# A change to a kernel

A Trainium2 kernel in raw Bass. Each change is traced through the code before it is run; then its result is given, and at the end why.

## The inputs

From the reference program:

~~~python
kernel_name = 'mk_hybrid_d2_jaxref_r4_5d9b63'
~~~

The reference program's inputs, by name, type and shape:

~~~text
L0_attn_a_x: float32 [8, 512, 256]
L0_attn_a_W_q: float32 [256, 256]
L0_attn_a_W_k: float32 [256, 256]
L0_attn_a_W_v: float32 [256, 256]
L0_attn_a_W_o: float32 [256, 256]
L0_attn_a_W_down_kv: float32 [256, 64]
L0_attn_a_W_up_k: float32 [64, 256]
L0_attn_a_W_up_v: float32 [64, 256]
L0_attn_b_Wqkv: float32 [256, 768]
L0_attn_b_Wo: float32 [256, 256]
L0_ffn_Wg: float32 [256, 256]
L0_ffn_bg: float32 [256]
L0_ffn_We: float32 [8, 256, 256]
L0_ffn_be: float32 [8, 256]
L1_attn_a_qkv_w: float32 [768, 256]
L1_attn_a_out_w: float32 [256, 256]
L1_attn_a_out_b: float32 [256]
L1_attn_b_w_dk: float32 [256, 128]
L1_attn_b_b_dk: float32 [128]
L1_attn_b_w_dv: float32 [256, 128]
L1_attn_b_b_dv: float32 [128]
L1_attn_b_w_uk: float32 [128, 256]
L1_attn_b_b_uk: float32 [256]
L1_attn_b_w_uv: float32 [128, 256]
L1_attn_b_b_uv: float32 [256]
L1_attn_b_w_o: float32 [256, 256]
L1_attn_b_b_o: float32 [256]
L1_ffn_Wr: float32 [256, 8]
L1_ffn_W1: float32 [8, 256, 1024]
L1_ffn_W2: float32 [8, 1024, 256]
~~~

## The kernel

This version passes the check below. Parts that the changes do not touch are left out, as marked.

~~~python
from contextlib import ExitStack
import numpy as np
import concourse.bass as bass
from concourse import mybir
F32, BF16 = mybir.dt.float32, mybir.dt.bfloat16
I32, U32 = mybir.dt.int32, mybir.dt.uint32
ALU, ACT, AX = mybir.AluOpType, mybir.ActivationFunctionType, mybir.AxisListType
P = 128
NB, S, D = 8, 512, 256
H, HD = 16, 16
E = 8
F = 1024
# ... lines 13 to 15 left out
def apart(eng, value, held):
    if isinstance(value, int):
        return value
    value = eng.to_reg(value)
    eng.wait_ge(held, 16)
    return value
# ... lines 22 to 33 left out
    slot, back, weight = (g[n][:, t0:t0 + nt] for n in ("slot", "back", "weight"))
    te, wg, bg, nmr, loaded = g["te"][half], g["wg"], g["bg"], g["nmr"], g["gate_loaded"]
# ... lines 36 to 38 left out
        def sb(name, shape, dt):
            return ctx.enter_context(nc.sbuf_tensor(f"{g['layer']}r{half}_{name}", shape, dt))
        def sem(name):
            return nc.alloc_semaphore(f"{g['layer']}r{half}_{name}")
        psT = ctx.enter_context(nc.psum_tensor(f"{g['layer']}r{half}_turned", [P, 2, S], F32))
        psL = ctx.enter_context(nc.psum_tensor(f"{g['layer']}r{half}_logits", [P, 2, LP, 2, D], F32))
        psR = ctx.enter_context(nc.psum_tensor(f"{g['layer']}r{half}_ranks", [P, nt, E], F32))
        psC = ctx.enter_context(nc.psum_tensor(f"{g['layer']}r{half}_totals", [P, nt, E], F32))
# ... lines 47 to 52 left out
            first = sb("first", [P, nt], U32)
# ... lines 54 to 135 left out
            def normalise(q):
                if capacity:
                    return
                for t in range(4):
                    i = q * 4 + t
                    act.activation(XN[:, i + t0, :], X[:, i + t0, :], ACT.Identity, bias=nmr[:, bass.ds(i + t0, 1)],
                                   scale=RSTD[:, 0, bass.ds(i + t0, 1)]).then_inc(xn_ready, 1)
# ... lines 143 to 182 left out
            def normalise(q):
                if not capacity:
                    return
                for t in range(4):
                    i = t0 + q * 4 + t
                    dve.tensor_scalar(XN[:, i, :], X[:, i, :], MV[:, i, 0:1], RSTD[:, 0, bass.ds(i, 1)],
                                      ALU.subtract, ALU.mult).then_inc(xn_ready, 1)
# ... lines 190 to 295 left out
def experts_small(nc, g, half, alongside):
    te, we, be, xe, ye = g["te"][half], g["we"], g["be"], g["xe"][half], g["ye"][half]
    RING = 8
    with ExitStack() as ctx:
        def sb(name, shape, dt):
            return ctx.enter_context(nc.sbuf_tensor(f"{g['layer']}x{half}_{name}", shape, dt))
        def sem(name):
            return nc.alloc_semaphore(f"{g['layer']}x{half}_{name}")
        psT = ctx.enter_context(nc.psum_tensor(f"{g['layer']}x{half}_turned", [P, 2, S], F32))
        psY = ctx.enter_context(nc.psum_tensor(f"{g['layer']}x{half}_results", [P, 2, S], F32))
# ... lines 306 to 312 left out
        def tile_experts(engine, b):
            _, at = nc.values_load_multi_w_load_instructions(te[0:1, bass.ds(b * RING, RING)], engines=[engine], min_val=0,
# ... lines 315 to 339 left out
        def _(pe):
# ... lines 341 to 356 left out
            def ring(b, more):
                at = tile_experts(mybir.EngineType.PE, b)
# ... lines 359 to 384 left out
        def _(dve):
# ... lines 386 to 391 left out
            def ring(b):
                at = tile_experts(mybir.EngineType.DVE, b)
# ... lines 394 to 401 left out
        st = ctx.enter_context(nc.sbuf_tensor(f"{g['layer']}s_st", [P, 4, 6], F32))
        relu_done, added, bns_done = (nc.alloc_semaphore(f"{g['layer']}s_{n}") for n in ("relu_done", "added", "bns_done"))
# ... lines 404 to 427 left out
def experts_large(nc, g, ins, last_layer):
# ... lines 429 to 431 left out
    with ExitStack() as ctx:
        def sb(name, shape, dt):
            return ctx.enter_context(nc.sbuf_tensor(f"{g['layer']}x_{name}", shape, dt))
        def sem(name):
            return nc.alloc_semaphore(f"{g['layer']}x_{name}")
        psT = ctx.enter_context(nc.psum_tensor(f"{g['layer']}x_turned", [P, 2, S], F32))
        psH = ctx.enter_context(nc.psum_tensor(f"{g['layer']}x_inner", [P, 3, S], F32))
        psY = ctx.enter_context(nc.psum_tensor(f"{g['layer']}x_results", [P, 2, S], F32))
# ... lines 440 to 493 left out
        def _(pe):
# ... lines 495 to 526 left out
            def pair(j, more):
# ... lines 528 to 539 left out
        def _(act):
# ... lines 541 to 553 left out
            def pair(j, more):
# ... lines 555 to 564 left out
        def _(dve):
# ... lines 566 to 579 left out
            def pair(j):
# ... lines 581 to 599 left out
def global_tensors(nc, ctx):
    def sb(name, shape, dt):
        return ctx.enter_context(nc.sbuf_tensor(name, shape, dt))
    g = {"X": sb("X", [P, NT, D], F32), "MV": sb("MV", [P, NT, 2], F32), "RSTD": sb("RSTD", [P, 2, NT], F32),
         "ident": sb("ident_sb", [P, P], F32), "identb": sb("identb", [P, P], BF16), "eps": sb("eps", [P, 1], F32),
         "before": sb("before", [P, P], BF16), "ones": sb("ones", [P, P], BF16),
         "con_sb": sb("con_sb", [P, CON_WIDTH], F32),
         "cleared": nc.alloc_semaphore("cleared"),
         "xe": [nc.dram_tensor(f"dispatched{h}", [HALF_SLOTS, D], F32, kind="Internal").ap() for h in range(2)],
         "ye": [nc.dram_tensor(f"results{h}", [HALF_SLOTS, D], F32, kind="Internal").ap() for h in range(2)],
         "cap_xe": nc.dram_tensor("cap_dispatched", [CAP_SLOTS, D], F32, kind="Internal").ap(),
         "cap_ye": nc.dram_tensor("cap_results", [CAP_SLOTS + 1, D], F32, kind="Internal").ap()}
# ... lines 612 to 624 left out
def routed_layer(nc, g, ins, capacity, last_layer=False):
    with ExitStack() as ctx:
        def sb(name, shape, dt):
            return ctx.enter_context(nc.sbuf_tensor(f"{g['layer']}_{name}", shape, dt))
        g = dict(g, XN=sb("XN", [P, NT, D], F32), slot=sb("slot", [P, NT], I32), back=sb("back", [P, NT], I32),
# ... lines 630 to 632 left out
                 gate_loaded=nc.alloc_semaphore(f"{g['layer']}_gate_loaded"))
        scattered = [nc.alloc_semaphore(f"{g['layer']}_scattered{h}") for h in range(2)]
        first, second = range(HALF_TILES), range(HALF_TILES, NT)
# ... lines 636 to 647 left out
        loaded = nc.alloc_semaphore(f"{g['layer']}_weights_loaded")
        gathered_early = nc.alloc_semaphore(f"{g['layer']}_gathered_early")
        gathered = [nc.alloc_semaphore(f"{g['layer']}_gathered{i}") for i in range(8)]
# ... lines 651 to 676 left out
def prepare(nc, g, w, folded):
# ... lines 678 to 682 left out
    with ExitStack() as ctx:
        X, MV = g["X"], g["MV"]
        before = ctx.enter_context(nc.sbuf_tensor("before_f", [P, P], F32))
# ... lines 686 to 689 left out
        kb = ctx.enter_context(nc.sbuf_tensor("fold_kb", [P, 2], F32))
# ... lines 691 to 694 left out
        def sem(name):
            return nc.alloc_semaphore(f"fold_{name}")
        loaded = {n: sem(f"{n}_loaded") for n in ("a", "c", "d")}
# ... lines 698 to 773 left out
        def _(dve):
# ... lines 775 to 782 left out
            dve.tensor_tensor(vb[:, :], psF[:, 0, 2:4], t["buv"][:, :], ALU.add).then_inc(bias_done, 1)
            dve.tensor_tensor(kb[:, :], psF[:, 0, 0:2], t["buk"][:, :], ALU.add).then_inc(bias_done, 1)
            dve.wait_ge(bias_done, 2)
            dve.tensor_copy(vbw[:, :, :], vb[:, :].unsqueeze(2).to_broadcast([P, 2, P])).then_inc(bias_done, 1)
            dve.wait_ge(xb_ready, 1)
            dve.tensor_tensor(xb[:, :], psF[:, 7, 0:D], t["bo"][:, :], ALU.add).then_inc(bias_done, 1)
            dve.wait_ge(con_loaded, 48)
            dve.tensor_copy(g["identb"][:, :], g["ident"][:, :])
            dve.tensor_copy(g["before"][:, :], before[:, :])
def mha_layer(nc, g, ins, decay, scale, project_q, biased, aside=()):
    X, MV, RSTD = g["X"], g["MV"], g["RSTD"]
    ident, identb = g["ident"], g["identb"]
# ... lines 795 to 832 stand in the diff
    PREV = ["OT3", "aT0", "aT1", "Wo0", "Wo1"]
    assert USES == sorted(USES) and {n for _, n in USES} == {*PRO, *PREV, "OT0", "OT1", "OT2", "mT0", "mT1", "mT2", "mT3"}
    MID = [n for _, n in USES]
# ... lines 836 to 842 stand in the diff
        if tag == "first":
            return len(ORDER["pre"])
        if tag == "post":
            return base("last", NB - 1) + len(ORDER["last"])
        return (b - 1) * len(MID) + (len(ORDER["pre"]) + len(ORDER["first"]))
    def use(tag, b, name):
        return base(tag, b) + ORDER[tag].index(name)
# ... lines 850 to 858 left out
    with ExitStack() as ctx:
        def sb(name, shape, dt):
            return ctx.enter_context(nc.sbuf_tensor(f"{g['layer']}_{name}", shape, dt))
        def sem(name):
            return nc.alloc_semaphore(f"{g['layer']}_{name}")
        psA = ctx.enter_context(nc.psum_tensor(f"{g['layer']}_scores_q", [P, 3, S], F32))
        psB = ctx.enter_context(nc.psum_tensor(f"{g['layer']}_scores_k", [P, 2, S], F32))
        psO = ctx.enter_context(nc.psum_tensor(f"{g['layer']}_out_heads", [P, S], F32))
        psM = ctx.enter_context(nc.psum_tensor(f"{g['layer']}_work", [P, 2, S], F32))
        wk, wv, wo = (sb(n, [P, 2, D], F32) for n in ("wk", "wv", "wo"))
# ... lines 869 to 876 stand in the diff
        Vraw, Vaug = sb("Vraw", [P, 4, D], F32), sb("Vaug", [P, 4, H, 32], F32)
        mx, mr = sb("mx", [P, 2, 4, 4], F32), sb("mr", [P, 4, 4], F32)
        mp, mT = sb("mp", [P, 4, 3, 4], BF16), sb("mT", [12, S], BF16)
# ... lines 880 to 883 left out
        if decay:
            tab = sb("tab", [P, 2, S], F32)
# ... lines 886 to 888 left out
        else:
            tab = sb("tab", [P, 2, S], F32)
            sh = sb("sh", [P, 2, S], F32)
# ... lines 892 to 898 stand in the diff
        ones_set = sem("ones_set")
        root, rstd_done = sem("root"), sem("rstd_done")
        xn_ready = sem("xn_ready")
        xbias_done = sem("xbias_done")
        m_ready = sem("work_ready")
# ... lines 904 to 911 stand in the diff
        b_ready, exp_done = sem("b_ready"), sem("exp_done")
        e_ready, e_exp, sel_done = sem("e_ready"), sem("e_exp"), sem("sel_done")
        vaug_done, pv_done, o_taken = sem("vaug_done"), sem("pv_done"), sem("o_taken")
# ... lines 915 to 917 left out
        tiles = {"wq": wq, "wk": wk, "wv": wv, "wo": wo, "tab": tab}
        if decay:
            tiles["corr"] = corr
# ... lines 921 to 972 stand in the diff
                for v in range(NV):
# ... lines 974 to 1017 stand in the diff
        def _(pe):
            def work(tag, b, nb, name):
                m, before = bank(tag, b, name), emptied(tag, b, name) - 1
                if not (isinstance(before, int) and before == 0):
                    pe.wait_ge(m_taken[m], before)
                kind, n = name[:-1], int(name[-1])
                if name in ("k0", "aT0", "Wo0"):
                    first, second = {"k0": ("xT0", "xT1"), "aT0": ("OT3", "OT3"), "Wo0": ("aT0", "aT1")}[name]
                    if bank(tag, b, first) not in (m, bank(tag, b, second)):
                        pe.wait_ge(m_taken[bank(tag, b, first)], emptied(tag, b, first))
                    if bank(tag, b, second) != m:
                        pe.wait_ge(m_taken[bank(tag, b, second)], emptied(tag, b, second))
                if kind == "xT":
                    pe.wait_ge(xn_ready, (nb + 1) * XN)
                    for t in range(4):
                        src = xn[:, t, n * P:(n + 1) * P]
# ... lines 1034 to 1057 left out
                elif kind == "Wo":
                    for t in range(2):
                        for c in range(2):
                            tok = (2 * n + t) * P
                            last = pe.matmul(psM[:, m, t * D:(t + 1) * D], attnT[:, c, tok:tok + P], wo[:, c, :],
                                             start=(c == 0), stop=(c == 1))
                last.then_inc(m_ready, 1)
# ... lines 1065 to 1071 stand in the diff
                hh = 4 * (grp % 2) + h
                pe.matmul(psA[:, A_BANK[k], :], QS[0:96, 0, c, hh, qt * P:(qt + 1) * P],
                          KS[0:96, NV - 1, c, hh, :], start=True, stop=True).then_inc(a_ready, 1)
            def exp_scores(b, s):
                grp, kt, h = s // 16, s // 4 % 4, s % 4
# ... lines 1077 to 1092 left out
                if decay and h == 3:
                    kk = s // 4
# ... lines 1095 to 1100 left out
                    last.then_inc(e_ready, 1)
            def value_sums(b, kk):
                grp, kt = kk // 4, kk % 4
                if kk == 0:
                    pe.wait_ge(vaug_done, b + 1)
                if kt == 0 and not (isinstance(b, int) and b * 4 + grp < 1):
                    pe.wait_ge(o_taken, b * 4 + grp)
                pe.wait_ge(sel_done if decay else exp_done, (b * 16 + (kk + 1)) * (2 if decay else 4))
                if decay and kt:
                    for h in range(4):
                        pe.matmul(psO[32 * h:32 * h + 32, kt * P:(kt + 1) * P], Vaug[:, kt, 4 * grp + h, :],
# ... lines 1112 to 1118 stand in the diff
                                         low[:, kk % 2, h, :], start=False, stop=False)
                last.then_inc(pv_done, 1)
            for name in ORDER["pre"][:-1]:
                if name in ("k0", "q0", "v0"):
                    pe.wait_ge(loaded_by[f"w{name[0]}"], 16)
                work("pre", 0, 0, name)
# ... lines 1125 to 1131 left out
            pe.wait_ge(ones_set, 1 + NV)
            pe.wait_ge(loaded_by["wo"], 16)
            def body(tag, b):
                for s in range(64):
                    grp, o = divmod(s, 16)
                    exp_scores(b, s)
                    if o % 4 == PV_AT:
                        if s > PV_AT:
                            value_sums(b, s // 4 - 1)
                        elif tag != "first":
                            value_sums(b - 1, 15)
                    for ahead, of, a in groups(s, tag, A_AT):
                        max_scores(b + ahead, of, a)
                    for at, name in USES:
                        if at == s and name in ORDER[tag]:
# ... lines 1147 to 1153 stand in the diff
            for name in ORDER["post"]:
                work("post", NB, NB - 1, name)
        @block.scalar
        def _(act):
            act.activation(RSTD[:, 1, :], MV[:, :, 1], ACT.Sqrt, bias=g["eps"][:, :]).then_inc(root, 1)
            act.activation(warm[:, :], g["eps"][:, :], ACT.Exp)
            if biased:
                act.wait_ge(loaded_by["kb"], 16)
            def take(tag, b, nb, name):
                act.wait_ge(m_ready, use(tag, b, name) + 1)
                kind, n, m = name[:-1], int(name[-1]), bank(tag, b, name)
                if kind == "xT":
                    if not project_q and not (isinstance(nb, int) and nb == 0):
# ... lines 1167 to 1180 stand in the diff
                    ins_ = act.copy(Vraw[:, 2 * n:2 * n + 2, :].rearrange("p t d -> p (t d)"), psM[:, m, :])
                elif kind == "mT":
                    grp = nb * 4 + n
                    if not (isinstance(grp, int) and grp == 0):
                        act.wait_ge(rows_loaded, grp * (16 * ROW_DMAS))
                    ins_ = act.copy(mT[:, :], psM[:, m, :].bitcast(BF16)[0:12, 0:S])
                else:
                    ins_ = act.copy(attnT[:, n, :], psM[:, m, :])
                ins_.then_inc(m_taken[m], 1)
# ... lines 1190 to 1196 stand in the diff
                if v == 0 and f"{o}{c}" in PRO:
                    take("pre", 0, 0, f"{o}{c}")
                if i:
                    middle_part(0, i - 1)
            middle_part(0, NCH - 1)
            for name in ("v0", "v1", "mT0"):
                take("pre", 0, 0, name)
            def take_heads(b, grp):
                act.wait_ge(pv_done, b * 16 + (4 * grp + 4))
                n = b * 4 + grp
                act.copy(Osb[:, :], psO[:, :]).then_inc(o_taken, 1)
            def body(tag, b):
                for s in range(64):
# ... lines 1210 to 1218 stand in the diff
                        if not (isinstance(b, int) and b * 16 + kk < 2):
                            act.wait_ge(pv_done, b * 16 + (kk - 1))
                        act.activation(low[:, kk % 2, :, :].rearrange("p h q -> p (h q)"), psA[:, 2, :], ACT.Exp,
                                       scale=scale).then_inc(e_exp, 1)
                    if o == PV_AT + 1:
                        if grp:
                            take_heads(b, grp - 1)
                        elif tag != "first":
                            take_heads(b - 1, 3)
                    for at, name in USES:
                        if at + 1 == s and name in ORDER[tag] and name in BY_ACT:
                            nb = b - 1 if name in PREV else b + 1 if name in PRO + ["mT0"] else b
                            take(tag, b, nb, name)
                    if tag != "last":
                        for j in range(NCH):
# ... lines 1234 to 1240 stand in the diff
            for name in ("aT0", "aT1"):
                take("post", NB, NB - 1, name)
        @block.vector
        def _(dve):
# ... lines 1245 to 1247 left out
            def normalise(nb, t):
                i = nb * 4 + t
                if project_q:
                    dve.tensor_scalar(xn[:, t, :], X[:, i, :], MV[:, i, 0:1], RSTD[:, 0, bass.ds(i, 1)],
                                      ALU.subtract, ALU.mult).then_inc(xn_ready, 1)
                    return
                for c in range(2):
                    half = slice(c * P, (c + 1) * P)
                    dve.tensor_scalar(xn[:, t, half].rearrange("p (a y h) -> p h y a", a=8, y=2),
                                      X[:, i, half].rearrange("p (h y a) -> p h y a", y=2, a=8), MV[:, i, 0:1],
                                      RSTD[:, 0, bass.ds(i, 1)], ALU.subtract, ALU.mult).then_inc(xn_ready, 1)
# ... lines 1259 to 1265 stand in the diff
                cnt = nb * NCH + (j - 1)
                if not (isinstance(cnt, int) and cnt <= 0):
                    dve.wait_ge(r1_done, apart(dve, cnt, loaded))
                if decay:
                    dve.tensor_tensor(fc[:, j % 2, :], src, tab[:, v, :], ALU.mult).then_inc(rot_done, 1)
# ... lines 1271 to 1283 stand in the diff
                if a == 0 and not (isinstance(nb, int) and nb * 4 + grp < 2):
                    dve.wait_ge(ms_done, apart(dve, nb * 16 + 4 * (grp - 1), loaded))
                qt, h = divmod(a, 4)
                if decay:
                    if not (isinstance(nb, int) and nb * 64 + k < 2):
                        dve.wait_ge(a_done, apart(dve, nb * 64 + (k - 1), loaded))
# ... lines 1290 to 1293 left out
            def split_maxima(tag, b, nb, grp):
                n = nb * 4 + grp
                dve.wait_ge(a_done, (n + 1) * NAG)
# ... lines 1297 to 1328 left out
            def add_out(tag, b, nb, name):
                j = int(name[-1])
                n, m = use(tag, b, name), bank(tag, b, name)
                dve.wait_ge(m_ready, n + 1)
# ... lines 1333 to 1336 left out
                dve.tensor_tensor(xs, xs, psM[:, m, :].rearrange("p (t d) -> p t d", t=2), ALU.add).then_inc(m_taken[m], 1)
                dve.wait_ge(m_taken[m], apart(dve, emptied(tag, b, name), loaded))
                for t in range(2):
                    dve.bn_stats(st[:, t, :], X[:, i + t, :]).then_inc(bns_done, 1)
                dve.wait_ge(bns_done, apart(dve, nb * 4 + (2 * j + 2), loaded))
                for t in range(2):
                    dve.bn_aggr(mv[:, t, :], st[:, t, :]).then_inc(agg_done, 1)
                dve.wait_ge(agg_done, nb * 4 + (2 * j + 2))
                dve.tensor_copy(MV[:, bass.ds(i, 2), :], mv[:, :, :])
# ... lines 1346 to 1359 stand in the diff
                maxima(0, 0, a)
            split_maxima("pre", 0, 0, 0)
            for g in (1, 2):
# ... lines 1363 to 1375 stand in the diff
                        maxima(b + ahead, of, a)
                    for ahead, of, a in groups(s, tag, SPLIT_AT):
                        split_maxima(tag, b, b + ahead, of)
                    for at, name in USES:
                        if at + 1 == s and name in ORDER[tag] and name not in BY_ACT:
                            nb = b - 1 if name in PREV else b
                            (normalise_heads if name[:2] == "OT" else add_out)(tag, b, nb, name)
                    if tag != "last":
# ... lines 1384 to 1395 stand in the diff
        def _(pool):
            for v in range(NV):
                nc.gpsimd.memset(KS[96:99, v, :, :, :], 1.0).then_inc(ones_set, 1)
                pool.wait_ge(ones_set, v + 1)
            nc.gpsimd.memset(Vaug[:, :, :, 16:32], 1.0).then_inc(ones_set, 1)
            pool.wait_ge(ones_set, NV + 1)
            pool.wait_ge(loaded_by["xb" if biased else "tab"], 16)
            def add_bias(nb):
                pool.wait_ge(xn_ready, (nb + 1) * XN)
                xs = X[:, bass.ds(nb * 4, 4), :]
                nc.gpsimd.tensor_tensor(xs, xs, xb[:, :].unsqueeze(1).to_broadcast([P, 4, D]), ALU.add).then_inc(
                    xbias_done, 1)
# ... lines 1408 to 1414 stand in the diff
                lo = low[:, kk % 2, :, :]
                nc.gpsimd.affine_select(out=lo, in_=lo, compare_op=ALU.is_ge, fill=0.0, base=-1,
                                        pattern=[[0, 4], [1, P]], channel_multiplier=-1).then_inc(sel_done, 1)
            if biased:
                add_bias(0)
            def body(tag, b):
                for s in range(64):
                    if decay and s % 4 == 3:
                        select(b, s // 4)
                    if tag == "first" and s % 4 == 0 and ASIDE_FROM <= s < ASIDE_FROM + 4 * len(aside):
                        aside[(s - ASIDE_FROM) // 4](pool)
# ... lines 1426 to 1439 stand in the diff
    X, MV, RSTD, ident = g["X"], g["MV"], g["RSTD"], g["ident"]
    scale = 1.0 / D ** 0.5
    WI = 6
    with ExitStack() as ctx:
        def sb(name, shape):
            return ctx.enter_context(nc.sbuf_tensor(f"{g['layer']}_{name}", shape, F32))
        def ps(name, shape):
            return ctx.enter_context(nc.psum_tensor(f"{g['layer']}_{name}", shape, F32))
        def sem(name):
            return nc.alloc_semaphore(f"{g['layer']}_{name}")
# ... lines 1450 to 1458 left out
        loaded, root, rstd_done = sem("loaded"), sem("root"), sem("rstd_done")
# ... lines 1460 to 1525 left out
            def body(b, p, last=False):
                def ahead(i):
                    if not last:
                        work(b + 1, 1 - p, i)
                ahead(0)
                turn(b, 0)
                ahead(1)
                values(b, p, 0)
                scores(b, p, 2)
                turn(b, 1)
                ahead(2)
                values(b, p, 1)
                scores(b, p, 3)
                turn(b, 2)
                ahead(3)
                values(b, p, 2)
                ahead(4)
                turn(b, 3)
                ahead(5)
                if not last:
                    scores(b + 1, 1 - p, 0)
                values(b, p, 3)
                if not last:
                    scores(b + 1, 1 - p, 1)
# ... lines 1550 to 1557 left out
        def _(act):
            act.activation(RSTD[:, 1, :], MV[:, :, 1], ACT.Sqrt, bias=g["eps"][:, :]).then_inc(root, 1)
            def take(b, p, i):
                act.wait_ge(w_ready, b * WI + (i + 1))
                src = psW[:, i % 2, :]
# ... lines 1563 to 1594 left out
            def body(b, p, last=False):
                def ahead(i):
                    if not last:
                        take(b + 1, 1 - p, i)
                ahead(0)
                take_probs(b, 0)
                ahead(1)
                exps(b, 2)
                take_probs(b, 1)
                ahead(2)
                exps(b, 3)
                take_probs(b, 2)
                ahead(3)
                ahead(4)
                take_probs(b, 3)
                ahead(5)
                if not last:
                    exps(b + 1, 0)
                    exps(b + 1, 1)
# ... lines 1614 to 1621 left out
        def _(dve):
# ... lines 1623 to 1626 left out
            def normalise(b, p):
                if not (isinstance(b, int) and b < 2):
                    dve.wait_ge(w_ready, b * WI - 10)
                for t in range(4):
                    i = b * 4 + t
                    dve.tensor_scalar(xn[:, p, t, :], X[:, i, :], MV[:, i, 0:1], RSTD[:, 0, bass.ds(i, 1)],
                                      ALU.subtract, ALU.mult).then_inc(xn_ready, 1)
# ... lines 1634 to 1664 left out
            def body(b, p, more=True, last=False):
                maximum(b, 2)
                add_out(b, 0)
                maximum(b, 3)
                if more:
                    normalise(b + 2, p)
                add_out(b, 1)
                add_out(b, 2)
                if not last:
                    maximum(b + 1, 0)
                    maximum(b + 1, 1)
                add_out(b, 3)
# ... lines 1677 to 1693 left out
def hybrid_stack(nc, w, out):
    with ExitStack() as ctx:
        g = global_tensors(nc, ctx)
        folded = {n: nc.dram_tensor(f"folded_{n}", s, F32, kind="Internal").ap() for n, s in FOLDED.items()}
        experts_a = {"wg": w["gate_a"], "bg": w["gate_bias"], "we": w["we"], "be": w["be"]}
        experts_b = {"wg": w["gate_b"], "w1": w["w1"], "w2": w["w2"], "out": out}
        decay = {"load": [("wk", folded["a_wk"]), ("tab", w["decay_tab"]), ("wq", w["a_wq"]), ("wv", folded["a_wv"]),
# ... lines 1701 to 1730 left out
def tables():
# ... lines 1732 to 1737 left out
    decay = np.broadcast_to(np.stack([np.exp(.01 * (i - S / 2)), np.exp(-.01 * (i - S / 2))]), (P, 2, S))
# ... lines 1739 to 1784 left out
~~~

## The check

Each version is built for the chip and then run in the instruction-level simulator with its race detector on. The run must end, and the outputs must be finite and agree with the reference within bounds. A version can fail by a data race, a semaphore race, a deadlock, NaN or inf, wrong values, a read of memory that it has not written, or a refusal by the build. The simulator fills memory that was never written with NaN and refuses most reads of bytes that still belong to an earlier tile.

## Change 1, to the kernel above

~~~diff
--- before.py
+++ after.py
@@ -795,38 +795,35 @@
     NV = 2 if decay else 1
     NCH = 4 * NV
     NAG = 16
+    SPAN, SPLIT_BEFORE = (-26, -11), -10
     if decay:
-        MAXIMA_SPAN = [(-20, -9), (-22, -13), (-20, -9), (-21, -11)]
-        SPLIT_BEFORE, PV_AT, THIRD_AT = -9, 3, 1
-        USES = [(6, "OT3"), (7, "xT0"), (8, "xT1"), (10, "mT1"), (11, "aT0"), (12, "k0"), (13, "k1"), (15, "aT1"),
-                (16, "q0"), (19, "q1"), (21, "OT0"), (23, "Wo0"), (23, "Wo1"), (24, "v0"), (26, "mT2"), (28, "v1"),
-                (40, "OT1"), (41, "mT3"), (54, "OT2"), (58, "mT0")]
-        ROTATE_AT, FIRST_AT = [12, 13, 16, 17, 20, 21, 24, 25], [13, 14, 17, 18, 20, 21, 25, 26]
-        MIDDLE_AT = [15, 16, 19, 20, 21, 24, 28, 28]
+        PV_AT = 3
+        USES = [(0, "xT0"), (1, "xT1"), (3, "k0"), (5, "q0"), (7, "OT3"), (8, "mT1"), (10, "aT0"), (11, "k1"), (13, "q1"),
+                (14, "aT1"), (17, "Wo0"), (18, "Wo1"), (22, "OT0"), (24, "mT2"), (26, "v0"), (28, "v1"), (38, "OT1"),
+                (40, "mT3"), (54, "OT2"), (56, "mT0")]
+        ROTATE_AT, MIDDLE_AT = [6, 7, 10, 15, 18, 21, 25, 28], [11, 14, 17, 21, 24, 27, 31, 34]
     elif project_q:
-        MAXIMA_SPAN = [(-20, -9), (-24, -9), (-24, -12), (-21, -8)]
-        SPLIT_BEFORE, PV_AT, THIRD_AT = -8, 2, 1
-        USES = [(4, "OT3"), (5, "xT0"), (6, "xT1"), (7, "aT0"), (8, "k0"), (10, "mT1"), (12, "k1"), (13, "aT1"),
-                (14, "q0"), (16, "Wo0"), (17, "q1"), (19, "Wo1"), (20, "OT0"), (25, "v0"), (26, "mT2"), (28, "v1"),
-                (36, "OT1"), (42, "mT3"), (55, "OT2"), (58, "mT0")]
-        ROTATE_AT, FIRST_AT = [10, 13, 17, 24], [15, 19, 25, 27]
-        MIDDLE_AT = [17, 20, 28, 29]
+        PV_AT = 2
+        USES = [(0, "xT0"), (1, "xT1"), (3, "k0"), (5, "q0"), (6, "OT3"), (8, "mT1"), (10, "aT0"), (11, "k1"), (13, "q1"),
+                (14, "aT1"), (17, "Wo0"), (19, "Wo1"), (21, "OT0"), (24, "mT2"), (26, "v0"), (28, "v1"), (37, "OT1"),
+                (40, "mT3"), (53, "OT2"), (56, "mT0")]
+        ROTATE_AT, MIDDLE_AT = [6, 8, 14, 17], [13, 19, 25, 31]
     else:
-        MAXIMA_SPAN = [(-20, -9), (-24, -9), (-24, -11), (-21, -9)]
-        SPLIT_BEFORE, PV_AT, THIRD_AT = -9, 2, 2
-        USES = [(4, "OT3"), (5, "xT0"), (6, "xT1"), (7, "aT0"), (8, "k0"), (10, "mT1"), (11, "k1"), (13, "aT1"),
-                (16, "Wo0"), (19, "Wo1"), (20, "OT0"), (25, "v0"), (26, "mT2"), (28, "v1"), (36, "OT1"), (42, "mT3"),
-                (55, "OT2"), (57, "mT0")]
-        ROTATE_AT, FIRST_AT = [10, 13, 19, 24], [15, 19, 25, 27]
-        MIDDLE_AT = [17, 20, 29, 30]
-    A_AT = [[first + (last - first) * a // 15 for a in range(NAG)] for first, last in MAXIMA_SPAN]
+        PV_AT = 2
+        USES = [(0, "xT0"), (1, "xT1"), (3, "k0"), (6, "OT3"), (8, "mT1"), (10, "aT0"), (11, "k1"), (14, "aT1"),
+                (17, "Wo0"), (19, "Wo1"), (21, "OT0"), (24, "mT2"), (26, "v0"), (28, "v1"), (37, "OT1"), (40, "mT3"),
+                (53, "OT2"), (56, "mT0")]
+        ROTATE_AT, MIDDLE_AT = [6, 7, 14, 15], [13, 19, 25, 31]
+    assert SPAN[1] - SPAN[0] == NAG - 1
+    A_AT = [[SPAN[0] + a for a in range(NAG)]] * 4
+    NORMALISE_AT = 56
     SPLIT_AT = [[SPLIT_BEFORE]] * 4
     ASIDE_FROM = 32
     A_RING = 2 if decay else 3
     A_BANK = [a % A_RING for a in range(63)] + [1]
     A_LAST = [max(i for i in range(-64, a) if A_BANK[i % 64] == A_BANK[a]) for a in range(64)]
     ROW_DMAS = 3 * NV
-    PSLOTS = 4 if decay else 2
+    PSLOTS = 3 if decay else 2
     XN = 4 if project_q else 8
     KQ = ["k0", "k1"] + (["q0", "q1"] if project_q else [])
     PRO = ["xT0", "xT1"] + KQ + ["v0", "v1"]
@@ -836,7 +833,9 @@
     ORDER = {"pre": PRO + ["mT0"], "first": [n for n in MID if n not in PREV], "mid": MID,
              "last": [n for n in MID if n not in PRO + ["mT0"]], "post": PREV}
     BY_ACT = PRO + ["mT0", "mT1", "mT2", "mT3", "aT0", "aT1"]
-    CHAINS = [(o, c, v) for o in "kq" for c in range(2) for v in range(NV)]
+    CHAINS = [(o, c, v) for c in range(2) for o in "kq" for v in range(NV)]
+    HALF_CHAINS = NCH // 2
+    RING = 3 if decay else 4
     def base(tag, b):
         if tag == "pre":
             return 0
@@ -869,8 +868,8 @@
         wq = sb("wq", [P, 2, D], F32) if project_q else None
         xn, xnT = sb("xn", [P, 4, D], F32), sb("xnT", [P, 2, S], F32)
         f, fc = sb("f", [P, 2, S], F32), sb("fc", [P, 2, S], F32)
-        rr = sb("rr", [P, 2, S], F32)
-        parts = sb("parts", [P, 2, 3, S], BF16)
+        rr = sb("rr", [P, RING, S], F32)
+        parts = sb("parts", [P, RING, 3, S], BF16)
         QS = sb("QS", [99, NV, 2, 8, S], BF16)
         KS = sb("KS", [99, NV, 2, 8, S], BF16)
         probs = sb("probs", [P, PSLOTS, 4, S], F32)
@@ -892,7 +891,7 @@
         if biased:
             kb = sb("kb", [P, 2], F32)
             xb = sb("xb", [P, D], F32)
-        scr = nc.dram_tensor(f"{g['layer']}_parts_dram", [2, NV, 2, 3, P, S], BF16, kind="Internal").ap()
+        scr = nc.dram_tensor(f"{g['layer']}_parts_dram", [NB * 2 * NV * 2 * 3, P, S], BF16, kind="Internal").ap()
         loaded_by = {name: sem(f"{name}_loaded") for name, _ in ins["load"]}
         loaded = loaded_by["wk"]
         folded = sem("folded")
@@ -904,8 +903,8 @@
         m_taken = [sem(f"work_taken{i}") for i in range(2)]
         rot_done, sin_done, sum_done = sem("rot_done"), sem("sin_done"), sem("sum_done")
         p0_done, r1_done, p1_done, p2_done = (sem(n) for n in ("p0_done", "r1_done", "p1_done", "p2_done"))
-        scr_written = [sem(f"scr_written{i}") for i in range(2)]
-        half_loaded = [sem(f"half_loaded{i}") for i in range(2)]
+        scr_written = [sem(f"scr_written{i}") for i in range(RING)]
+        grp_loaded = [sem(f"group_loaded{i}") for i in range(4)]
         a_ready, a_done = sem("a_ready"), sem("a_done")
         ms_done = sem("max_split")
         rows_loaded = sem("rows_loaded")
@@ -921,52 +920,62 @@
         if biased:
             tiles["kb"], tiles["xb"] = kb, xb
         def wait_parts(eng, nb, j):
-            cnt = nb * (16 * NCH // 2) + 16 * (j // 2)
-            if not (isinstance(cnt, int) and cnt == 0):
-                eng.wait_ge(scr_written[j % 2], cnt)
-        def rotary_sums(eng, nb, pair):
-            for j in (pair, pair + 1) if not decay else ():
-                eng.wait_ge(rot_done, nb * 8 + (2 * j + 2))
-                eng.tensor_tensor(sh[:, j % 2, :], sh[:, j % 2, :], tab[:, 1, :], ALU.mult).then_inc(sin_done, 1)
-                eng.wait_ge(sin_done, nb * NCH + (j + 1))
-                eng.tensor_tensor(fc[:, j % 2, :], fc[:, j % 2, :], sh[:, j % 2, :], ALU.add).then_inc(sum_done, 1)
-        def leave_first(eng, nb, pair):
-            for j in (pair, pair + 1):
-                eng.wait_ge(p0_done, nb * NCH + (j + 1))
-                eng.tensor_tensor(rr[:, j % 2, :], fc[:, j % 2, :], parts[:, j % 2, 0, :], ALU.subtract).then_inc(r1_done, 1)
-        def leave_second(eng, nb, pair):
-            for j in (pair, pair + 1):
-                eng.wait_ge(p1_done, nb * NCH + (j + 1))
-                eng.tensor_tensor(parts[:, j % 2, 2, :], rr[:, j % 2, :], parts[:, j % 2, 1, :],
-                                  ALU.subtract).then_inc(p2_done, 1)
+            n = nb * NCH + j
+            if n >= RING:
+                eng.wait_ge(scr_written[n % RING], 16 * (n // RING))
+        def rotary_sums(eng, nb, j):
+            if decay:
+                return
+            eng.wait_ge(rot_done, nb * 8 + (2 * j + 2))
+            eng.tensor_tensor(sh[:, j % 2, :], sh[:, j % 2, :], tab[:, 1, :], ALU.mult).then_inc(sin_done, 1)
+            eng.wait_ge(sin_done, nb * NCH + (j + 1))
+            eng.tensor_tensor(fc[:, j % 2, :], fc[:, j % 2, :], sh[:, j % 2, :], ALU.add).then_inc(sum_done, 1)
+        def first_part(eng, nb, j):
+            if decay:
+                eng.wait_ge(rot_done, nb * 8 + (j + 1))
+            else:
+                eng.wait_ge(sum_done, nb * NCH + (j + 1))
+            wait_parts(eng, nb, j)
+            eng.tensor_copy(parts[:, (nb * NCH + j) % RING, 0, :], fc[:, j % 2, :]).then_inc(p0_done, 1)
+            eng.wait_ge(p0_done, nb * NCH + (j + 1))
+            eng.tensor_tensor(rr[:, (nb * NCH + j) % RING, :], fc[:, j % 2, :], parts[:, (nb * NCH + j) % RING, 0, :], ALU.subtract).then_inc(r1_done, 1)
+        def last_part(eng, nb, j):
+            eng.wait_ge(p1_done, nb * NCH + (j + 1))
+            eng.tensor_tensor(parts[:, (nb * NCH + j) % RING, 2, :], rr[:, (nb * NCH + j) % RING, :], parts[:, (nb * NCH + j) % RING, 1, :],
+                              ALU.subtract).then_inc(p2_done, 1)
         block = ctx.enter_context(nc.Block())
         @block.sync
         def _(sp):
             for name, src in ins["load"]:
                 sp.dma_start(tiles[name][:], src).then_inc(loaded_by[name], 16)
+            def part_of(nb, o, c, v):
+                return (((nb * 2 + "kq".index(o)) * NV + v) * 2 + c) * 3
             def write_parts(nb, j):
                 o, c, v = CHAINS[j]
                 sp.wait_ge(p2_done, nb * NCH + (j + 1))
-                sp.dma_start(scr["kq".index(o), v, c].rearrange("s p t -> p s t"), parts[:, j % 2, :, :]).then_inc(
-                    scr_written[j % 2], 16)
-            def load_keys(c):
+                sp.dma_start(scr[bass.ds(part_of(nb, o, c, v), 3)].rearrange("s p t -> p s t"), parts[:, (nb * NCH + j) % RING, :, :]).then_inc(
+                    scr_written[(nb * NCH + j) % RING], 16)
+            def load_group(nb, grp):
+                c, h0 = grp // 2, 4 * (grp % 2)
+                if not (isinstance(nb, int) and nb == 0):
+                    sp.wait_ge(b_ready, apart(sp, nb * 64 + (16 * grp - 48), loaded))
+                    if decay:
+                        sp.wait_ge(e_ready, nb * 16 + (4 * grp - 12))
+                for n in range(nb * NCH + c * HALF_CHAINS, nb * NCH + (c + 1) * HALF_CHAINS):
+                    sp.wait_ge(scr_written[n % RING], 16 * (n // RING + 1))
                 for v in range(NV):
                     for at, n in ((0, 3), (48, 2), (80, 1)):
-                        dst = KS[at:at + 16 * n, v, c, :, :].rearrange("p h t -> p (h t)")
-                        src = scr[0, v, c][0:n].rearrange("s (d h) t -> (s d) (h t)", d=16)
-                        sp.dma_start(dst, src).then_inc(half_loaded[c], 16)
-            def load_queries(c):
+                        dst = KS[at:at + 16 * n, v, c, h0:h0 + 4, :].rearrange("p h t -> p (h t)")
+                        src = scr[bass.ds(part_of(nb, "k", c, v), n)].rearrange("s (d h) t -> s d h t", d=16)
+                        src = src[:, :, h0:h0 + 4, :].rearrange("s d h t -> (s d) (h t)")
+                        sp.dma_start(dst, src).then_inc(grp_loaded[grp], 16)
                 for v in range(NV):
                     for part, (at, n) in enumerate(((0, 3), (48, 2), (80, 1))):
-                        dst = QS[at:at + 16 * n, v, c, :, :].rearrange("p h t -> p (h t)")
-                        one = scr[1, v, c][part].rearrange("(d h) t -> d (h t)", d=16)
-                        src = bass.AP(one.tensor, one.offset, [[0, n]] + [list(x) for x in one.ap])
-                        sp.dma_start(dst, src if n > 1 else one).then_inc(half_loaded[c], 16)
-            def load_half(nb, c):
-                for n in range(2):
-                    sp.wait_ge(scr_written[n], (nb + 1) * (16 * NCH // 2))
-                load_keys(c)
-                load_queries(c)
+                        dst = QS[at:at + 16 * n, v, c, h0:h0 + 4, :].rearrange("p h t -> p (h t)")
+                        one = scr[bass.ds(part_of(nb, "q", c, v) + part, 1)].rearrange("s (d h) t -> (s d) h t", d=16)
+                        one = one[:, h0:h0 + 4, :].rearrange("d h t -> d (h t)")
+                        src = one.unsqueeze(0).to_broadcast([n, 16, 4 * S]) if n > 1 else one
+                        sp.dma_start(dst, src).then_inc(grp_loaded[grp], 16)
             def max_rows(tag, b, nb, grp):
                 sp.wait_ge(m_taken[bank(tag, b, f"mT{grp}")], emptied(tag, b, f"mT{grp}"))
                 c, h0 = grp // 2, 4 * (grp % 2)
@@ -974,44 +983,32 @@
                     for s in range(3):
                         sp.dma_start(QS[96 + s:97 + s, v, c, h0:h0 + 4, :], mT[4 * s:4 * s + 4, :]).then_inc(
                             rows_loaded, 16)
-            for j in range(NCH // 2):
-                write_parts(0, j)
-            for n in range(2):
-                sp.wait_ge(scr_written[n], 16 * NCH // 4)
-            load_keys(0)
-            for j in range(NCH // 2, NCH):
-                write_parts(0, j)
-            for n in range(2):
-                sp.wait_ge(scr_written[n], 16 * NCH // 2)
-            load_queries(0)
+            for c in range(2):
+                for j in range(c * HALF_CHAINS, (c + 1) * HALF_CHAINS):
+                    write_parts(0, j)
+                load_group(0, 2 * c)
+                load_group(0, 2 * c + 1)
             max_rows("pre", 0, 0, 0)
             def body(tag, b):
                 if tag != "first":
-                    sp.wait_ge(b_ready, apart(sp, b * 64, loaded))
-                    if decay:
-                        sp.wait_ge(e_ready, b * 16)
-                load_half(b, 1)
+                    load_group(b, 3)
+                max_rows(tag, b, b, 1)
                 if tag == "last":
-                    for grp in (1, 2, 3):
-                        max_rows(tag, b, b, grp)
+                    max_rows(tag, b, b, 2)
+                    max_rows(tag, b, b, 3)
                     return
-                max_rows(tag, b, b, 1)
-                for c in range(2):
-                    sp.wait_ge(half_loaded[c], (b + 1) * (16 * 6 * NV))
-                cut = 6 if decay else 2
-                for j in range(cut):
+                for j in range(HALF_CHAINS):
                     write_parts(b + 1, j)
+                load_group(b + 1, 0)
                 max_rows(tag, b, b, 2)
-                for j in range(cut, NCH):
+                for j in range(HALF_CHAINS, NCH):
                     write_parts(b + 1, j)
-                sp.wait_ge(b_ready, apart(sp, b * 64 + 32, loaded))
-                if decay:
-                    sp.wait_ge(e_ready, b * 16 + 8)
-                load_half(b + 1, 0)
+                load_group(b + 1, 1)
                 max_rows(tag, b, b, 3)
+                load_group(b + 1, 2)
                 max_rows(tag, b, b + 1, 0)
             body("first", 0)
-            with sp.Fori(1, NB - 1) as b:
+            for b in range(1, NB - 1):
                 body("mid", b)
             body("last", NB - 1)
         @block.tensor
@@ -1065,7 +1062,7 @@
             def max_scores(nb, grp, a):
                 k = grp * NAG + a
                 if a == 0:
-                    pe.wait_ge(half_loaded[grp // 2], (nb + 1) * (16 * 6 * NV))
+                    pe.wait_ge(grp_loaded[grp], (nb + 1) * (16 * 6 * NV))
                 if not (isinstance(nb, int) and nb * 64 + A_LAST[k] < 0):
                     pe.wait_ge(a_done, nb * 64 + (A_LAST[k] + 1))
                 c, (qt, h) = grp // 2, divmod(a, 4)
@@ -1112,7 +1109,7 @@
                                   low[:, kk % 2, h, :], start=False, stop=False)
                 for h in range(4):
                     last = pe.matmul(psO[32 * h:32 * h + 32, :], Vaug[:, kt, 4 * grp + h, :],
-                                     probs[:, kk % PSLOTS, h, :], start=(kt == 0), stop=(kt == 3))
+                                     probs[:, (b * 16 + kk) % PSLOTS, h, :], start=(kt == 0), stop=(kt == 3))
                 if decay and not kt:
                     for h in range(4):
                         last = pe.matmul(psO[32 * h:32 * h + 32, 0:P], Vaug[:, kt, 4 * grp + h, :],
@@ -1147,7 +1144,7 @@
                             nb = b - 1 if name in PREV else b + 1 if name in PRO + ["mT0"] else b
                             work(tag, b, nb, name)
             body("first", 0)
-            with pe.Fori(1, NB - 1) as b:
+            for b in range(1, NB - 1):
                 body("mid", b)
             body("last", NB - 1)
             value_sums(NB - 1, 15)
@@ -1167,14 +1164,14 @@
                         act.wait_ge(rot_done, nb * 8)
                     ins_ = act.copy(xnT[:, n, :], psM[:, m, :])
                 elif kind in "kq":
-                    u = 2 * (kind == "q") + n
-                    cnt = nb * 8 + (2 * u - 2)
+                    cnt = nb * 8 + (4 * n + 2 * (kind == "q") - 2 if project_q else 4 * n - 6)
                     if not (isinstance(cnt, int) and cnt <= 0):
                         act.wait_ge(rot_done, cnt)
+                    slot = int(kind == "q") if project_q else n
                     if biased:
-                        ins_ = act.activation(f[:, n, :], psM[:, m, :], ACT.Identity, bias=kb[:, n:n + 1])
+                        ins_ = act.activation(f[:, slot, :], psM[:, m, :], ACT.Identity, bias=kb[:, n:n + 1])
                     else:
-                        ins_ = act.copy(f[:, n, :], psM[:, m, :])
+                        ins_ = act.copy(f[:, slot, :], psM[:, m, :])
                 elif kind == "v":
                     if not (isinstance(nb, int) and nb == 0):
                         act.wait_ge(vaug_done, nb)
@@ -1190,7 +1187,7 @@
             def middle_part(nb, j):
                 act.wait_ge(r1_done, nb * NCH + (j + 1))
                 wait_parts(act, nb, j)
-                act.copy(parts[:, j % 2, 1, :], rr[:, j % 2, :]).then_inc(p1_done, 1)
+                act.copy(parts[:, (nb * NCH + j) % RING, 1, :], rr[:, (nb * NCH + j) % RING, :]).then_inc(p1_done, 1)
             for name in ORDER["pre"][:2]:
                 take("pre", 0, 0, name)
             for i, (o, c, v) in enumerate(CHAINS):
@@ -1210,9 +1207,9 @@
                     grp, o = divmod(s, 16)
                     kk, h = s // 4, s % 4
                     if h == 0 and not (isinstance(b, int) and b * 16 + kk < PSLOTS):
-                        act.wait_ge(pv_done, b * 16 + (kk - PSLOTS + 1))
+                        act.wait_ge(pv_done, b * 16 + kk - PSLOTS + 1)
                     act.wait_ge(b_ready, b * 64 + (s + 1))
-                    act.activation(probs[:, kk % PSLOTS, h, :], psB[:, s % 2, :], ACT.Exp, scale=scale).then_inc(
+                    act.activation(probs[:, (b * 16 + kk) % PSLOTS, h, :], psB[:, s % 2, :], ACT.Exp, scale=scale).then_inc(
                         exp_done, 1)
                     if decay and h == 3:
                         act.wait_ge(e_ready, b * 16 + (kk + 1))
@@ -1234,7 +1231,7 @@
                             if MIDDLE_AT[j] == s:
                                 middle_part(b + 1, j)
             body("first", 0)
-            with act.Fori(1, NB - 1) as b:
+            for b in range(1, NB - 1):
                 body("mid", b)
             body("last", NB - 1)
             take_heads(NB - 1, 3)
@@ -1259,7 +1256,7 @@
             def rotate(tag, b, nb, j):
                 o, c, v = CHAINS[j]
                 if project_q or o == "k":
-                    of, src = f"{o}{c}", f[:, c, :]
+                    of, src = f"{o}{c}", f[:, int(o == "q") if project_q else c, :]
                 else:
                     of, src = f"xT{c}", xnT[:, c, :]
                 dve.wait_ge(m_taken[bank(tag, b, of)], apart(dve, emptied(tag, b, of), loaded))
@@ -1271,13 +1268,6 @@
                 else:
                     dve.stream_shuffle(sh[:, j % 2, :], src, [i ^ 8 for i in range(32)]).then_inc(rot_done, 1)
                     dve.tensor_tensor(fc[:, j % 2, :], src, tab[:, 0, :], ALU.mult).then_inc(rot_done, 1)
-            def first_part(nb, j):
-                if decay:
-                    dve.wait_ge(rot_done, nb * 8 + (j + 1))
-                else:
-                    dve.wait_ge(sum_done, nb * NCH + (j + 1))
-                wait_parts(dve, nb, j)
-                dve.tensor_copy(parts[:, j % 2, 0, :], fc[:, j % 2, :]).then_inc(p0_done, 1)
             def maxima(nb, grp, a):
                 k = grp * NAG + a
                 dve.wait_ge(a_ready, apart(dve, nb * 64 + (k + 1), loaded))
@@ -1346,14 +1336,16 @@
             for t in range(4):
                 normalise(0, t)
             dve.wait_ge(loaded_by["tab"], 16)
-            for j in range(0, NCH, 2):
+            for j in range(NCH):
                 rotate("pre", 0, 0, j)
-                rotate("pre", 0, 0, j + 1)
                 rotary_sums(dve, 0, j)
-                first_part(0, j)
-                first_part(0, j + 1)
-                leave_first(dve, 0, j)
-                leave_second(dve, 0, j)
+                first_part(dve, 0, j)
+                if j:
+                    last_part(dve, 0, j - 1)
+            last_part(dve, 0, NCH - 1)
+            dve.wait_ge(m_ready, use("pre", 0, "xT1") + 1)
+            for t in range(4):
+                normalise(1, t)
             if decay:
                 dve.wait_ge(loaded_by["corr"], 16)
             for a in range(NAG):
@@ -1363,13 +1355,13 @@
                 for a in range(NAG):
                     if 16 * g + A_AT[g][a] < 0:
                         maxima(0, g, a)
-            def body(tag, b):
+            def body(tag, b, more=True):
                 for s in range(64):
                     grp, o = divmod(s, 16)
-                    if s == 0 and tag != "last":
-                        dve.wait_ge(m_ready, base(tag, b))
-                    if s < 4 and tag != "last":
-                        normalise(b + 1, s)
+                    if s == NORMALISE_AT and more:
+                        dve.wait_ge(m_ready, use(tag, b, "xT1") + 1)
+                    if NORMALISE_AT <= s < NORMALISE_AT + 4 and more:
+                        normalise(b + 2, s - NORMALISE_AT)
                     if s == 2:
                         lay_values(tag, b)
                     for ahead, of, a in groups(s, tag, A_AT):
@@ -1384,12 +1376,10 @@
                         for j in range(NCH):
                             if ROTATE_AT[j] == s:
                                 rotate(tag, b, b + 1, j)
-                            if FIRST_AT[j] == s:
-                                first_part(b + 1, j)
             body("first", 0)
-            with dve.Fori(1, NB - 1) as b:
-                body("mid", b)
-            body("last", NB - 1)
+            for b in range(1, NB - 1):
+                body("mid", b, b < NB - 2)
+            body("last", NB - 1, False)
             for name in ("OT3", "Wo0", "Wo1"):
                 (normalise_heads if name[:2] == "OT" else add_out)("post", NB, NB - 1, name)
         @block.gpsimd
@@ -1408,7 +1398,7 @@
             def select(b, kk):
                 kt = kk % 4
                 pool.wait_ge(exp_done, apart(pool, b * 64 + (4 * kk + 4), loaded))
-                diag = probs[:, kk % PSLOTS, :, kt * P:(kt + 1) * P]
+                diag = probs[:, (b * 16 + kk) % PSLOTS, :, kt * P:(kt + 1) * P]
                 nc.gpsimd.affine_select(out=diag, in_=diag, compare_op=ALU.is_ge, fill=0.0, base=0,
                                         pattern=[[0, 4], [-1, P]], channel_multiplier=1).then_inc(sel_done, 1)
                 pool.wait_ge(e_exp, apart(pool, b * 16 + (kk + 1), loaded))
@@ -1426,14 +1416,14 @@
                     if tag != "last":
                         if biased and s == 4:
                             add_bias(b + 1)
-                        for j in range(0, NCH, 2):
-                            if ROTATE_AT[j + 1] + 1 == s:
+                        for j in range(NCH):
+                            if ROTATE_AT[j] + 1 == s:
                                 rotary_sums(pool, b + 1, j)
-                                leave_first(pool, b + 1, j)
-                            if ROTATE_AT[j + 1] + 1 + THIRD_AT == s:
-                                leave_second(pool, b + 1, j)
+                                first_part(pool, b + 1, j)
+                            if MIDDLE_AT[j] + 1 == s:
+                                last_part(pool, b + 1, j)
             body("first", 0)
-            with pool.Fori(1, NB - 1) as b:
+            for b in range(1, NB - 1):
                 body("mid", b)
             body("last", NB - 1)
 def single_head_layer(nc, g, ins):
~~~

### Trace

1. Hunks in order.
 - Schedule tables: SPAN, USES, ROTATE_AT and MIDDLE_AT are new, FIRST_AT and THIRD_AT go, NORMALISE_AT=56, and decay PSLOTS goes 4→3.
 - CHAINS becomes c-major, with HALF_CHAINS and RING=3/4.
 - `rr` and `parts` get RING slots; `scr` gets a region per batch.
 - Semaphores: `scr_written` ×RING, `grp_loaded` ×4.
 - Helpers: `first_part` (copy plus subtract) and `last_part`.
 - SP loads by group; its waits on `half_loaded` before rewriting scr go.
 - PE waits on `grp_loaded`; probs is indexed by `(b * 16 + kk) % PSLOTS`.
 - ACT: new `f` slot and rot_done count.
 - DVE: normalise runs two batches ahead; first_part moves to Pool.
 - All Fori loops of `mha_layer` become Python loops.

2. Assert on USES. The decay times 0,1,3,5,7,8,10,11,13,14,17,18,22,24,26,28,38,40,54,56 ascend, and so do the other two lists. All PRO, PREV, OT and mT names occur. SPAN: -11+26=15=NAG-1. Both asserts hold.

3. Space. In decay rr is +2 KiB, parts +3 KiB and probs -8 KiB, so it shrinks. Otherwise it is +10 KiB, but NV=1 makes QS and KS 32 KiB together instead of 64. Not near the decay layer's total.

4. Does the `f` slot survive? With project_q, k uses slot 0 and q slot 1. Chains run k0,q0,k1,q1, two rot_done each. k1 waits nb*8+2 (k0 rotated), q1 nb*8+4 (q0 rotated), k0 nb*8-2 (previous k1, counts 5,6), q0 nb*8 (previous q1). Without q, k0 waits nb*8-6 (previous k0) and k1 nb*8-2. All exact.

5. Decay q1: ACT takes it at s=14 and needs the rotation that DVE does at s=15. A cycle? DVE s=15 needs PE's max_scores at s=15; PE's exp_scores(15) needs exp 13, and value_sums(2) needs Pool's select at s=11. ACT issued exp 14 before the take. Nothing there needs the take, so the cycle does not close.

6. Pre phase: PE works k0,k1,q0,q1 while ACT takes k0,q0,k1,q1. If banks alternate by use (`bank` is left out), k0,q0 share one bank and k1,q1 the other. PE's q0 needs only k0 emptied, and ACT's q0 only PE's fifth use. q1 waits for k1, taken before it. Counts per `m_taken` stay in order.

7. Ring. Chain n uses slot n%RING; `wait_parts` asks 16*(n//RING), all earlier writes of that slot. Decay batch 1, j=0: n=8, slot 2, earlier n=2,5, wait 32. rr is rewritten after the same wait, hence after p2 of n-3, which read it. Two writes of one slot are never in flight together, so `16 * (n // RING + 1)` has one meaning.

8. Ring deadlock in decay, mid trip. Pool's first_part runs at 7,8,11,16,19,22,26,29 and last_part at 12,15,18,22,25,28,32,35. j=3 (16) needs write 0 (p2 at 12). j=6 (26) needs write 3 (p2 at 22, earlier than j=5 in that step's loop). j=7 (29) needs write 4: SP must pass load_group(b+1,0), b_ready b*64+16, and max_rows(b,2), ACT s=25. ACT middle parts at 11,14,17,21,24,27,31,34 follow Pool's first parts. DVE rotate j=7 (28) needs r1 of j=5 (Pool 22). Pre: first_part j=7 needs write 4, whose last_part ran at j=5, with DVE and ACT both advancing. It moves. The NV=1 lists have RING=NCH=4 and more room.

9. Groups. Maxima of group g run at 16g-26..16g-11: group 0 of b+1 at 38..53, group 1 at 54..69, group 2 from 6, group 3 from 22. load_group(b+1,g) waits b_ready (b+1)*64+16g-48, that is 16,32,48 past b*64, and group 3 waits b*64 for its own batch: each time the old group's exp scores are over, and its max scores came earlier on PE. e_ready gives 4(g+1) likewise. Each load is 6*NV DMAs, and PE waits (nb+1)*96*NV. Group 0 is issued after Pool 22 and needed at 38. Split at 16g-10 precedes mT at 16g-8.

10. The removed waits on `half_loaded` guarded scr against rewriting. scr now has NB*2*NV*2*3 rows, and part_of ends at exactly that bound: nb=7,o=1,v=NV-1,c=1 gives the last three. No reuse. Key source: `(s d)` merges (stride 8*S, s stride 128*S), and heads h0..h0+4 are contiguous. Query source [n,16,4*S] against 16n partitions has the element order of the former hand-built AP.

11. Row order on SP: max_rows(b,2) after write 3, needed by PE s=32; max_rows(b,3) after Pool 35, needed at 48; max_rows(b+1,0) after b_ready 48, needed at the next s=0. mT takes wait on rows_loaded of the previous group, already issued.

12. xn: normalise(1) waits m_ready use("pre",xT1)+1, and normalise(b+2) waits body b's xT1. `more` is false at b=6 and for last, so batch 8 is never touched. xT at s=0 finds xn_ready full. add_bias(b+1) waits (b+2)*XN, so X is read before the bias goes in, and it does not touch b+2.

13. probs: index n reuses n-3 and needs pv_done n-2; the code asks b*16+kk-3+1. Exp, select and matmul use one index. PE's value_sums(kk-3) runs at s=4kk-5 and Pool's select at 4kk-9, both before ACT's 4kk.

14. First_part on Pool: fp32 SBUF to bf16 SBUF, no PSUM. The copy is followed by a wait on p0_done before the subtract.

15. PE banks in the new USES: k0 waits for xT1's bank, aT0 shares OT3's parity (4/6 or 3/5), and Wo0 waits for aT1. xnT in the q-less layer waits rot_done nb*8. lay_values at s=2 waits on PE's s=3 value_sums, which needs only maxima up to s=2 (a_done two back, s=0).

16. Semaphores grow by three or four per attention layer; the total cannot be formed.

17. Weighing: no fault found. The riskiest new access is the ring slot of parts/rr written by Pool while SP may still read it; `eng.wait_ge(scr_written[n % RING], 16 * (n // RING))` closes it. Leftover risk is the semaphore total and the unseen `bank` and `groups`. The forecast is a pass.

Verdict before the run: it passes the check (chance of passing: 80 in 100).

### Result

The version passed the check. It also gave the right result on a Trainium2 chip.

## Why change 1 passed

A near version deadlocked:

~~~text
DeadlockException: Deadlock detected!
simulate(): machine quiescent with 46 timeline(s) still parked — deadlock:
  core 0 I-10968: parked on SemWait { wait: SyncWait { sync_type: semaphore, id: 125, ant_name: Some("decay_scr_written2"), wait_mode: sem_ge_imm, wait_value: Some(64), wait_reg: None }, receive_overhead_ns: 35 }
  core 0 I-1559: parked on SemWait { wait: SyncWait { sync_type: semaphore, id: 138, ant_name: Some("decay_sel_done"), wait_mode: sem_ge_imm, wait_value: Some(12), wait_reg: None }, receive_overhead_ns: 29 }
[cut]
~~~

From that version to this one:

~~~diff
--- before.py
+++ after.py
@@ -802,5 +802,5 @@
                 (14, "aT1"), (17, "Wo0"), (18, "Wo1"), (22, "OT0"), (24, "mT2"), (26, "v0"), (28, "v1"), (38, "OT1"),
                 (40, "mT3"), (54, "OT2"), (56, "mT0")]
-        ROTATE_AT, MIDDLE_AT = [6, 7, 9, 12, 15, 18, 21, 24], [12, 15, 18, 22, 25, 28, 31, 34]
+        ROTATE_AT, MIDDLE_AT = [6, 7, 10, 15, 18, 21, 25, 28], [11, 14, 17, 21, 24, 27, 31, 34]
     elif project_q:
         PV_AT = 2
~~~

The easiest place to break is Pool's own order in the decay layer. With `RING = 3 if decay else 4`, `first_part` of chain j waits in `wait_parts` for the write of chain j-3. SP issues that write only after `p2_done`, and the same Pool queue raises `p2_done` in `last_part`. So `last_part` of j-3 must come before `first_part` of j in Pool's program. This rule comes from the code.

In the passing lists, Pool runs the first parts at 7, 8, 11, 16, 19, 22, 26, 29 and the last parts at 12, 15, 18, 22, 25, 28, 32, 35. Chain 6 (26) follows the last part of chain 3 (22), and chain 7 (29) that of chain 4 (25). The lines that keep this are `ROTATE_AT, MIDDLE_AT = [6, 7, 10, 15, 18, 21, 25, 28], [11, 14, 17, 21, 24, 27, 31, 34]`.

The near version had `first_part` of chain 6 at 22 and `last_part` of chain 3 at 23. In batch 1, n is 14, slot 2, wait 16*(14//3) = 64. That is the message's `decay_scr_written2` at 64, likely Pool's I-10968. Pool then never reaches select 5 at 23, so a `sel_done` wait for 12 hangs, likely PE's `value_sums(0, 5)` in I-1559.

The trace in hindsight. The forecast was right. Step 8 decided it: it set Pool's first parts against its last parts, found chain 6 at 26 needing the last part at 22, and chain 7 at 29 needing write 4. Recounted, these hold. Step 17 named the ring wait as what protects the slot. That same wait hangs when the lists are misplaced, and step 8 covers this. Step 6 rested on the left-out `bank`, and step 15 on the left-out body of `lay_values`. The pass settles for this version the semaphore total of step 16 and the doubt about `bank` and `groups`.

To carry over. When a change lets one in-order queue both wait for a ring slot and run the step that lets that slot drain, list both schedules and check that item j-RING's last step precedes item j's first in program order, same-step loop order included.
